# A change to a kernel

A Trainium2 kernel in raw Bass. Each change is traced through the code before it is run; then its result is given, and at the end why.

## The inputs

From the reference program:

~~~python
kernel_name = 'mk_audio_tower_d1_tok_aud1d1024_r4_db41bc'
~~~

The reference program's inputs, by name, type and shape:

~~~text
x: float32 [16, 2048]
L0_tok_W_h: float32 [32, 1024]
L0_tok_b_h: float32 [1024]
L0_tok_W_o: float32 [1024, 256]
L0_tok_b_o: float32 [256]
L0_tok_W_r: float32 [32, 256]
L0_tok_b_r: float32 [256]
L0_attn_ln_gamma: float32 [256]
L0_attn_ln_beta: float32 [256]
L0_attn_W_qkv: float32 [256, 768]
L0_attn_b_qkv: float32 [768]
L0_attn_W_proj: float32 [256, 256]
L0_attn_b_proj: float32 [256]
L0_ffn_clip_x: float32 [1]
L0_ffn_clip_down: float32 [1]
L0_ffn_w_gate: float32 [704, 256]
L0_ffn_w_up: float32 [704, 256]
L0_ffn_w_down: float32 [256, 704]
~~~

## The kernel

This version passes the check below. Parts that the changes do not touch are left out, as marked.

~~~python
from contextlib import ExitStack
import concourse.bass as bass
from concourse import mybir
F32 = mybir.dt.float32
F32R = mybir.dt.float32r
BF16 = mybir.dt.bfloat16
ALU = mybir.AluOpType
ACT = mybir.ActivationFunctionType
AX = mybir.AxisListType
P = 128
# ... lines 11 to 16 stand in the diff
    eng.wait_ge(sem, 1)
def ge(eng, sem, n):
    if not isinstance(n, int) or n > 0:
        eng.wait_ge(sem, n)
def audio_tower(nc, x, W_h, b_h, W_o, b_o, W_r, b_r, ln_gamma, ln_beta, W_qkv, b_qkv, W_proj, b_proj,
                clip_x, clip_down, w_gate, w_up, w_down, out):
    NB, L = x.shape
    NTOK, D = out.shape[1], out.shape[2]
    TL = L // NTOK
    DIN, MID = W_h.shape
    FF = w_gate.shape[0]
# ... lines 28 to 33 stand in the diff
    KC = D // P
    FC = -(-FF // P)
    FL = FF - (FC - 1) * P
    FP = FC * P
    V1 = DH + 1
    WIN = 4 * DH
    BH = 64 // DH
    NCOL = MC + 2 * KC + 4
    assert NTOK == P and DIN == 32 and TL == 16 and D == 2 * P and H == 16 and GT == 512 and NB == 16
    with ExitStack() as ctx:
# ... lines 44 to 46 left out
        def sem(name):
            return ctx.enter_context(nc.semaphore(name))
        bank = [ctx.enter_context(nc.psum_tensor(f"bank{i}", [P, 512], F32)) for i in range(8)]
        ident = sb("ident", [P, P])
        ident_bf = sb("ident_bf", [P, P], BF16)
        ones = sb("ones", [P, P])
        head_mask = sb("head_mask", [P, BH])
        minus_half = sb("minus_half", [P, GB])
        h = sb("h", [P, NB, D])
        bo_row = sb("bo_row", [P, D])
        br_row = sb("br_row", [P, D])
        bp_row = sb("bp_row", [P, D])
        wp = sb("wp", [P, KC, D])
        wg_q = sb("wg_q", [P, 2 * FC, D], BF16)
        wd_q = sb("wd_q", [P, KC, FP], BF16)
        wg_T = sb("wg_T", [P, KC, 2, FP], BF16)
        wd_T = sb("wd_T", [P, FC, D], BF16)
        w_max = sb("w_max", [P, 2 * FC + KC])
        w_scale = sb("w_scale", [P, 2 * FC + KC])
        w_inv = sb("w_inv", [P, 2 * FC + KC])
        wd_diag = sb("wd_diag", [P, KC, P])
        down_scale = sb("down_scale", [P, D])
        clips = sb("clips", [1, 2])
        clip_sig = sb("clip_sig", [1, 2])
        stats = sb("stats", [P, 6])
        mv = sb("mv", [P, GB, 2])
        var2 = sb("var2", [P, GB])
        rstd = sb("rstd", [P, GB])
# ... lines 75 to 79 left out
        gu_scale = sb("gu_scale", [P, 2, FC])
        out_scale = sb("out_scale", [P, D])
        def at(offset, name, shape, dt=F32):
            n = mybir.dt.size(dt)
            for s in shape[1:]:
                n *= s
            return nc.alloc_sbuf_tensor_at(name, shape, dt, offset=offset), offset + (n + 31) // 32 * 32
        base = (nc.sbuf_base + 31) // 32 * 32
        qk_all, o = at(base, "qk_all", [P, 4, NB * NTOK])
# ... lines 89 to 97 stand in the diff
        cols_raw, o = at(o, "cols_raw", [NCOL, P])
        cols, o = at(o, "cols", [P, NCOL])
        bh = cols[:, 0:MC]
        gamma = cols[:, MC:MC + KC]
        beta = cols[:, MC + KC:MC + 2 * KC]
        bqk_raw = cols[:, MC + 2 * KC:NCOL]
        wo_hi, o = at(o, "wo_hi", [P, MC, D], F32R)
        wo_lo, o = at(o, "wo_lo", [P, MC, D], F32R)
        wq_hi, o = at(o, "wq_hi", [P, KC, 3 * D], F32R)
        wq_lo, o = at(o, "wq_lo", [P, KC, 3 * D], F32R)
        beta_wide, o = at(o, "beta_wide", [P, KC, P])
# ... lines 109 to 140 stand in the diff
        row_sum, o = at(o, "row_sum", [P, H])
# ... lines 142 to 152 stand in the diff
        xq_T, o = at(o, "xq_T", [P, KC, NB * NTOK], BF16)
        sg = [None, None]
        hq = [None, None]
        y = [None, None]
        for i in range(2):
            sg[i], o = at(o, f"sg{i}", [P, GT])
            hq[i], o = at(o, f"hq{i}", [P, FC, GT], BF16)
            y[i], o = at(o, f"y{i}", [P, GB, D])
        hi_f, o = at(o, "hi_f", [P, FC, GT])
# ... lines 162 to 168 stand in the diff
        ld_wo = sem("ld_wo")
        ld_wq = sem("ld_wq")
        ld_wp = sem("ld_wp")
        ld_ffn = sem("ld_ffn")
        ld_clip = sem("ld_clip")
        zeroed = sem("zeroed")
# ... lines 175 to 177 left out
        xm_all_done = sem("xm_all_done")
        w_split = sem("w_split")
        bias_ready = sem("bias_ready")
        bias_done = sem("bias_done")
# ... lines 182 to 184 left out
        xm_done = sem("xm_done")
        hid_ready = sem("hid_ready")
        silu_done = sem("silu_done")
        hi_done = sem("hi_done")
        lo_vec = sem("lo_vec")
        lo_pool = sem("lo_pool")
        wo_done = sem("wo_done")
        h_done = sem("h_done")
        st_done = sem("st_done")
        mv_done = sem("mv_done")
        var_done = sem("var_done")
        rstd_done = sem("rstd_done")
        xn_done = sem("xn_done")
        xnT_ready = sem("xnT_ready")
        xTh_done = sem("xTh_done")
        xTl_done = sem("xTl_done")
        qkv_ready = sem("qkv_ready")
# ... lines 202 to 207 stand in the diff
        qk_hi_done = sem("qk_hi_done")
        qk_lo_done = sem("qk_lo_done")
        km_done = sem("km_done")
# ... lines 211 to 249 left out
        y_done = sem("y_done")
        st_out = [sem("st_out0"), sem("st_out1")]
        def row(v):
# ... lines 253 to 284 stand in the diff
            def store(g, p):
                sp.wait_ge(y_done, GB * (g + 1))
                sp.dma_start(out[bass.ds(g * GB, GB), :, :].rearrange("b n d -> n b d"), y[p][:])\
                    .then_inc(st_out[p], 16)
            with sp.Fori(0, NG // 2) as i:
                store(2 * i, 0)
                store(2 * i + 1, 1)
            for p in range(2):
                sp.wait_ge(st_out[p], 16 * (NG // 2))
        @block.scalar
        def _(act):
# ... lines 296 to 300 left out
            act.dma_start(wo_raw[:], W_o.rearrange("(m p) n -> p m n", p=P)).then_inc(ld_wo, 16)
            act.dma_start(bo_row[:], row(b_o)).then_inc(ld_wo, 16)
            act.dma_start(br_row[:], row(b_r)).then_inc(ld_wo, 16)
            act.dma_start(clips[:, 0:1], clip_x.rearrange("(a d) -> a d", a=1)).then_inc(ld_clip, 16)
            act.dma_start(clips[:, 1:2], clip_down.rearrange("(a d) -> a d", a=1)).then_inc(ld_clip, 16)
            act.wait_ge(ld_clip, 32)
            act.activation(clip_sig[:], clips[:], ACT.Sigmoid).then_inc(sig_done, 1)
            for i in range(NG):
# ... lines 309 to 348 stand in the diff
                act.activation(prob[:, u, :, :], prob[:, u, :, :], ACT.Exp, scale=SCALE).then_inc(exp_done, 1)
            def prob_out(b, u):
                t = 4 * b + u
                act.wait_ge(pT_ready, t + 1)
                ge(act, pv_done, t - 3)
                act.activation(prob_T[:, u, :], bank[4 + u % 2][:], ACT.Copy).then_inc(pT_done, 1)
            def cx_out(b):
                act.wait_ge(cxT_ready, b + 1)
                ge(act, proj_done, b)
                act.activation(flat(cx_T[:]), bank[7][:, 0:D], ACT.Copy).then_inc(cxT_done, 1)
            def attend(b, first=False, last=False):
# ... lines 360 to 407 left out
            def h_round(g):
                ge(act, hi_c_done, g)
                act.activation(hi_f[:], hT[:, :, bass.ds(g * GT, GT)], ACT.Copy, bias=MAGIC, scale=qsc[:, 1, 1:2])\
                    .then_inc(hi_f_done, 1)
            h_round(0)
            with act.Fori(1, NG) as g:
                h_round(g)
        @block.gpsimd
        def _(pool):
            pool.memset(ident[:], 0.0).then_inc(consts, 1)
            pool.memset(ones[:], 1.0).then_inc(consts, 1)
# ... lines 419 to 424 stand in the diff
            pool.wait_ge(consts, 8)
            pool.tensor_copy(ident_bf[:], ident[:]).then_inc(consts, 1)
            pool.wait_ge(ld_wq, 32)
            pool.wait_ge(cols_done, 1)
            for k in range(KC):
                pool.tensor_scalar(beta_wide[:, k, :], ones[:], beta[:, k:k + 1], 1.0, ALU.mult, ALU.mult)\
# ... lines 431 to 455 stand in the diff
                pool.wait_ge(ld_att[p], 16 * (turn + 1))
                pool.tensor_tensor(h[:, b, :], h[:, b, :], bp_row[:], ALU.add).then_inc(hb_done, 1)
                q, k = (qk[p][:, i:i + KC, :] for i in (0, KC))
                pool.tensor_scalar(qk_hi[p][:], q, 1.0, 1.0, ALU.mult, ALU.mult).then_inc(qk_hi_done, 1)
                pool.tensor_scalar(k_hi[p][:], k, 1.0, 1.0, ALU.mult, ALU.mult).then_inc(qk_hi_done, 1)
                pool.wait_ge(qk_hi_done, 2 * b + 2)
                pool.tensor_tensor(qk_lo[p][:, KC:2 * KC, :], k, k_hi[p][:].bitcast(F32), ALU.subtract)\
                    .then_inc(qk_lo_done, 1)
                pool.wait_ge(qk_lo_done, 2 * b + 1)
                pool.tensor_tensor(qk_lo[p][:, 0:KC, :], q, qk_hi[p][:].bitcast(F32), ALU.subtract)\
                    .then_inc(qk_lo_done, 1)
                for m in range(BH):
                    for km, raw in ((km_hi, k_hi[p][:]), (km_lo, qk_lo[p][:, KC:2 * KC, :])):
                        pool.tensor_scalar(km[p][:, :, m, :], raw.bitcast(F32), head_mask[:, m:m + 1], 1.0,
                                           ALU.mult, ALU.mult).then_inc(km_done, 1)
            def root(b, p):
                pool.wait_ge(var2_done, b + 1)
                ge(pool, xn2_done, b - 1)
                pool.tensor_tensor(rstd[:, p:p + 1], var2[:, p:p + 1], minus_half[:, 0:1], ALU.pow)\
# ... lines 475 to 481 stand in the diff
            for b in range(1, 4):
                row_parts(b + 2, b % 2, (b + 2) // 2)
                root(b - 1, 1 - b % 2)
            with pool.Fori(2, NB // 2 - 1) as i:
# ... lines 486 to 489 left out
            for b in range(NB - 3, NB):
                root(b, b % 2)
            def add_stream(g, p):
                for b in range(GB):
                    pool.wait_ge(y_mul, GB * g + b + 1)
                    pool.tensor_tensor(y[p][:, b, :], y[p][:, b, :], h[:, g * GB + b, :], ALU.add).then_inc(y_done, 1)
            with pool.Fori(0, NG // 2) as i:
# ... lines 497 to 499 left out
        def _(dve):
            dve.wait_ge(ld_x, 16)
            for s in (0, 2):
                dve.tensor_copy(x_stack[:, :, s, 0:TL], x_all[:]).then_inc(x_split, 1)
            for s in (1, 3):
                dve.wait_ge(x_split, s // 2 + 1)
                dve.tensor_tensor(x_stack[:, :, s, 0:TL], x_all[:], x_stack[:, :, s - 1, 0:TL].bitcast(F32),
# ... lines 507 to 522 stand in the diff
                ins = dve.tensor_scalar(wq_hi[:, k, :], wq_raw[:, k, :], gamma[:, k:k + 1], None, ALU.mult)
                ins.then_inc(wq_step, 1)
            for k in range(KC):
                dve.wait_ge(wq_step, k + 1)
                ins = dve.scalar_tensor_tensor(wq_lo[:, k, :], wq_raw[:, k, :], gamma[:, k:k + 1],
# ... lines 528 to 595 stand in the diff
                                  AX.X, ALU.max, apply_absolute_value=True).then_inc(wq_step, 1)
                dve.tensor_reduce(w_max[0:FL, (t + 1) * FC - 1:(t + 1) * FC], wg_raw[0:FL, (t + 1) * FC - 1, :],
                                  AX.X, ALU.max, apply_absolute_value=True).then_inc(wq_step, 1)
            dve.tensor_reduce(w_max[:, 2 * FC:], wd_raw[:, :, 0:FF], AX.X, ALU.max, apply_absolute_value=True)\
                .then_inc(wq_step, 1)
            dve.wait_ge(wq_step, KC + 6)
            dve.tensor_scalar(w_scale[:], w_max[:], 1.0 / QMAX, None, ALU.mult).then_inc(wq_step, 1)
            dve.wait_ge(wq_step, KC + 7)
            dve.reciprocal(w_inv[:], w_scale[:]).then_inc(wq_step, 1)
# ... lines 605 to 617 stand in the diff
                dve.wait_ge(scores_ready, 2 * b + u // 2 + 1)
                dve.tensor_reduce(row_max[:, u, :], s, AX.X, ALU.max).then_inc(max_done, 1)
                ge(dve, pT_ready, t - 3)
                dve.wait_ge(max_done, t + 1)
                dve.tensor_tensor(prob[:, u, :, :], s, row_max[:, u, :].rearrange("p (n a) -> p n a", a=1)
                                  .broadcast_to([P, BH, NTOK]), ALU.subtract).then_inc(sub_done, 1)
            def context(b):
                dve.wait_ge(pv_done, 4 * b + 4)
                c = bank[6][:, 0:H * V1].rearrange("p (h d) -> p h d", h=H)
                dve.tensor_scalar_max(row_sum[:].rearrange("p (h a) -> p h a", a=1), c[:, :, DH:V1], 1e-12)\
# ... lines 628 to 632 left out
                dve.tensor_tensor(cx[:], c[:, :, 0:DH], row_rcp[:].rearrange("p (h a) -> p h a", a=1)
                                  .broadcast_to([P, H, DH]), ALU.mult).then_inc(cx_done, 1)
            def stream2(b, p):
                dve.wait_ge(proj_done, b + 1)
                dve.wait_ge(hb_done, b + 1)
                dve.tensor_tensor(h[:, b, :], bank[7][:, D:2 * D], h[:, b, :], ALU.add).then_inc(h2_done, 1)
# ... lines 639 to 725 left out
            def h_quantise(g, p):
# ... lines 727 to 731 left out
                dve.tensor_scalar(hq[p][:], hi_c[:], QMAX, None, ALU.min).then_inc(hq_done, 1)
            def scale_out(g, p, k):
                for b in range(GB):
                    dve.wait_ge(down_ready, GB * g + b + 1)
                    ge(dve, st_out[p], 16 * k)
                    dve.tensor_tensor(y[p][:, b, :], bank[b][:, 0:D], out_scale[:], ALU.mult).then_inc(y_mul, 1)
            h_quantise(0, 0)
            h_quantise(1, 1)
            for g in range(NG):
                scale_out(g, g % 2, g // 2)
                if g + 2 < NG:
                    h_quantise(g + 2, g % 2)
        @block.tensor
        def _(pe):
            pe.wait_ge(x_split, 4)
            pe.wait_ge(consts, 8)
            for i in range(NG):
                for b in range(GB):
                    ins = pe.transpose(bank[2 + i][:, b * P:(b + 1) * P],
                                       x_stack[:, i * GB + b, :, :].bitcast(F32).rearrange("p s t -> p (s t)"), ident[:])
# ... lines 752 to 852 stand in the diff
                    pe.wait_ge(km_done, 2 * BH * (b + 1))
                for i, (q, k) in enumerate(((qk_hi[p][:, c], km_hi[p]), (qk_hi[p][:, c], km_lo[p]),
                                            (qk_lo[p][:, c], km_hi[p]))):
                    for r in range(2):
                        rows = slice(64 * r, 64 * (r + 1))
                        ins = pe.matmul(bank[2 * c + r][:], q[rows, :],
                                        k[rows, c, :, :].rearrange("p m t -> p (m t)"), start=(i == 0), stop=(i == 2))
                ins.then_inc(scores_ready, 1)
            def turn(b, u):
# ... lines 862 to 864 left out
                for n in range(BH):
                    ins = pe.transpose(bank[4 + u % 2][:, n * P:(n + 1) * P], prob[:, u, n, :], ident[:])
                ins.then_inc(pT_ready, 1)
            def weigh(b, u):
# ... lines 869 to 871 left out
                for n in range(BH):
                    head = BH * u + n
                    ins = pe.matmul(bank[6][:, head * V1:head * V1 + WIN], prob_T[:, u, n * P:(n + 1) * P],
                                    v_flat[:, bass.ds(b * H * V1 + head * V1, WIN)], start=True, stop=True)
                ins.then_inc(pv_done, 1)
            def turn_context(b):
                pe.wait_ge(cx_done, b + 1)
                ge(pe, h2_done, b)
                for k in range(KC):
                    ins = pe.transpose(bank[7][:, k * P:(k + 1) * P],
# ... lines 882 to 985 left out
~~~

## The check

Each version is built for the chip and then run in the instruction-level simulator with its race detector on. The run must end, and the outputs must be finite and agree with the reference within bounds. A version can fail by a data race, a semaphore race, a deadlock, NaN or inf, wrong values, a read of memory that it has not written, or a refusal by the build. The simulator fills memory that was never written with NaN and refuses most reads of bytes that still belong to an earlier tile.

## Change 1, to the kernel above

~~~diff
--- before.py
+++ after.py
@@ -11,6 +11,7 @@
 MAGIC = 12582912.0
 QMAX = 127.0
 EPS = 1e-5
+TB = 2
 GB = 4
 LO_ON_VECTOR = (2, 5, 7)
 def met(eng, sem):
@@ -28,6 +29,8 @@
     DH = 16
     H = D // DH
     SCALE = float(DH) ** -0.5
+    TG = NB // TB
+    TT = TB * NTOK
     NG = NB // GB
     GT = GB * NTOK
     MC = MID // P
@@ -89,9 +92,18 @@
         v_flat, o = at(o, "v_flat", [P, NB * H * V1 + WIN - V1])
         v_all = v_flat[:, 0:NB * H * V1].rearrange("p (b h d) -> p b h d", b=NB, h=H)
         end_a = o
-        x_all, o = at(end_a, "x_all", [P, NB, TL])
+        hid_hi = [None, None]
+        hid_lo = [None, None]
+        pair_at = [end_a, None, None]
+        for i in range(2):
+            hid_hi[i], o = at(pair_at[i], f"hid_hi{i}", [P, MC, TT], F32R)
+            hid_lo[i], pair_at[i + 1] = at(o, f"hid_lo{i}", [P, MC, TT], F32R)
+        rest = pair_at[2]
+        x_all, o = at(rest, "x_all", [P, NB, TL])
         xm_all, o = at(o, "xm_all", [P, NB * NTOK], F32R)
-        xm, o = at(o, "xm", [P, GT], F32R)
+        xm = [None, None]
+        for i in range(2):
+            xm[i], o = at(o, f"xm{i}", [P, TT], F32R)
         wh, o = at(o, "wh", [P, MID], F32R)
         wr, o = at(o, "wr", [P, D], F32R)
         wr_raw, o = at(o, "wr_raw", [P, D])
@@ -109,32 +121,35 @@
         bqk, o = at(o, "bqk", [P, 4])
         bv_raw, o = at(o, "bv_raw", [P, D])
         bv_row, o = at(o, "bv_row", [P, D])
-        hid, o = at(o, "hid", [P, MC, GT])
-        hid_hi, o = at(o, "hid_hi", [P, MC, GT], F32R)
-        hid_lo, after_lo = at(o, "hid_lo", [P, MC, GT], F32R)
-        wo_raw, o = at(o, "wo_raw", [P, MC, D])
+        hid, o = at(o, "hid", [P, MC, TT])
+        xn, o = at(o, "xn", [P, TB, D])
+        xT_hi, o = at(o, "xT_hi", [P, KC, TT], F32R)
+        xT_lo, o = at(o, "xT_lo", [P, KC, TT], F32R)
+        wg_raw, o = at(o, "wg_raw", [P, 2 * FC, D])
+        wd_raw, o = at(o, "wd_raw", [P, KC, FP])
+        assert o <= nc.sbuf_usable_end, (o, nc.sbuf_usable_end)
+        x_stack, o = at(pair_at[1], "x_stack", [P, NB, 4, DIN], F32R)
+        wh_raw, o = at(o, "wh_raw", [P, MID])
+        assert o <= pair_at[2]
+        wo_raw, o = at(end_a - P * 64 - P * 48, "wo_raw", [P, MC, D])
         wq_raw, o = at(o, "wq_raw", [P, KC, 3 * D])
-        xn, o = at(after_lo, "xn", [P, GB, D])
-        xT_hi, o = at(o, "xT_hi", [P, KC, GT], F32R)
-        xT_lo, end_b = at(o, "xT_lo", [P, KC, GT], F32R)
-        x_stack, o = at(after_lo, "x_stack", [P, NB, 4, DIN], F32R)
-        wh_raw, o = at(o, "wh_raw", [P, MID])
-        assert o <= end_b and end_b <= nc.sbuf_usable_end, (end_b, nc.sbuf_usable_end)
-        xn2, o = at(end_a, "xn2", [P, NB, D])
-        end_xn2 = o
+        assert o <= end_a
         qk = [None, None]
+        k_hi = [None, None]
         qk_hi = [None, None]
-        k_hi = [None, None]
         qk_lo = [None, None]
         km_hi = [None, None]
         km_lo = [None, None]
         for i in range(2):
-            qk[i], o = at(o, f"qk{i}", [P, 2 * KC, NTOK])
+            qk[i], o = at(pair_at[i], f"qk{i}", [P, 2 * KC, NTOK])
             k_hi[i], o = at(o, f"k_hi{i}", [P, KC, NTOK], F32R)
             qk_hi[i], o = at(o, f"qk_hi{i}", [P, KC, NTOK], F32R)
             qk_lo[i], o = at(o, f"qk_lo{i}", [P, 2 * KC, NTOK], F32R)
             km_hi[i], o = at(o, f"km_hi{i}", [P, KC, BH, NTOK], F32R)
             km_lo[i], o = at(o, f"km_lo{i}", [P, KC, BH, NTOK], F32R)
+            assert o <= pair_at[i + 1]
+        xn2, o = at(rest, "xn2", [P, NB, D])
+        end_xn2 = o
         prob, o = at(o, "prob", [P, 4, BH, NTOK])
         prob_T, o = at(o, "prob_T", [P, 4, BH * NTOK])
         row_max, o = at(o, "row_max", [P, 4, BH])
@@ -142,11 +157,9 @@
         row_rcp, o = at(o, "row_rcp", [P, H])
         cx, o = at(o, "cx", [P, H, DH])
         cx_T, o = at(o, "cx_T", [P, KC, NTOK])
-        wg_raw, o = at(o, "wg_raw", [P, 2 * FC, D])
-        wd_raw, o = at(o, "wd_raw", [P, KC, FP])
         assert o <= nc.sbuf_usable_end
         hT, o = at(base, "hT", [P, FC, NB * NTOK])
-        assert o <= end_a
+        assert o <= rest
         xi_f, o = at(end_xn2, "xi_f", [P, GB, D])
         xi_c, o = at(o, "xi_c", [P, GB, D], BF16)
         xi, o = at(o, "xi", [P, GB, D], BF16)
@@ -162,7 +175,8 @@
         hi_c, o = at(o, "hi_c", [P, FC, GT], BF16)
         assert o <= nc.sbuf_usable_end
         ld_x = sem("ld_x")
-        ld_w1 = sem("ld_w1")
+        ld_wh = sem("ld_wh")
+        ld_wr = sem("ld_wr")
         ld_cols = sem("ld_cols")
         cols_ready = sem("cols_ready")
         cols_done = sem("cols_done")
@@ -202,6 +216,8 @@
         qk_done = sem("qk_done")
         v_done = sem("v_done")
         wq_step = sem("wq_step")
+        w_round = sem("w_round")
+        w_int = sem("w_int")
         wT_ready = sem("wT_ready")
         wT_done = sem("wT_done")
         ld_att = [sem("ld_att0"), sem("ld_att1")]
@@ -253,32 +269,38 @@
             return v.rearrange("(a d) -> a d", a=1).broadcast_to([P, v.shape[0]])
         def flat(ap):
             return ap.rearrange("p a b -> p (a b)")
+        HALF = MC // 2
         LO_POOL = [m for m in range(MC) if m not in LO_ON_VECTOR]
+        WS_INV = KC + 8
         NV, NP_ = len(LO_ON_VECTOR), len(LO_POOL)
         block = ctx.enter_context(nc.Block())
         @block.sync
         def _(sp):
             sp.dma_start(x_all[:], x.rearrange("b (n t) -> n b t", t=TL)).then_inc(ld_x, 16)
             for i in range(4):
-                sp.dma_start(wh_raw[DIN * i:DIN * (i + 1), :], W_h).then_inc(ld_w1, 16)
-                sp.dma_start(wr_raw[DIN * i:DIN * (i + 1), :], W_r).then_inc(ld_w1, 16)
+                sp.dma_start(wh_raw[DIN * i:DIN * (i + 1), :], W_h).then_inc(ld_wh, 16)
+            for i in range(4):
+                sp.dma_start(wr_raw[DIN * i:DIN * (i + 1), :], W_r).then_inc(ld_wr, 16)
             sp.dma_start(wq_raw[:], W_qkv.rearrange("(k p) n -> p k n", p=P)).then_inc(ld_wq, 16)
             sp.dma_start(bv_raw[:], row(b_qkv[2 * D:3 * D])).then_inc(ld_wq, 16)
-            sp.dma_start(bp_row[:], row(b_proj)).then_inc(ld_wp, 16)
-            sp.dma_start(wp[:], W_proj.rearrange("(k p) n -> p k n", p=P)).then_inc(ld_wp, 16)
-            sp.wait_ge(qk_done, 4 * NG)
-            sp.wait_ge(v_done, 2 * NG)
-            sp.wait_ge(zeroed, 1)
             for t, w in enumerate((w_gate, w_up)):
                 sp.dma_start(wg_raw[:, t * FC:(t + 1) * FC - 1, :],
                              w[0:(FC - 1) * P, :].rearrange("(c p) d -> p c d", p=P)).then_inc(ld_ffn, 16)
+            sp.wait_ge(zeroed, 2)
+            for t, w in enumerate((w_gate, w_up)):
                 sp.dma_start(wg_raw[0:FL, (t + 1) * FC - 1, :], w[(FC - 1) * P:FF, :]).then_inc(ld_ffn, 16)
             sp.dma_start(wd_raw[:, :, 0:FF], w_down.rearrange("(k p) f -> p k f", p=P)).then_inc(ld_ffn, 16)
+            sp.dma_start(bp_row[:], row(b_proj)).then_inc(ld_wp, 16)
+            sp.dma_start(wp[:], W_proj.rearrange("(k p) n -> p k n", p=P)).then_inc(ld_wp, 16)
             def load(b, p):
                 ge(sp, km_done, 2 * BH * (b - 1))
                 sp.dma_start(qk[p][:], qk_all[:, :, bass.ds(b * NTOK, NTOK)]).then_inc(ld_att[p], 16)
+            sp.wait_ge(qk_done, 4)
+            sp.wait_ge(wo_done, NB - TB)
             load(0, 0)
+            sp.wait_ge(wo_done, NB)
             load(1, 1)
+            sp.wait_ge(qk_done, 4 * TG)
             with sp.Fori(1, NB // 2) as i:
                 load(2 * i, 0)
                 load(2 * i + 1, 1)
@@ -309,40 +331,58 @@
                 act.wait_ge(xT_ready, i + 1)
                 act.activation(xm_all[:, i * GT:(i + 1) * GT], bank[2 + i][:], ACT.Copy).then_inc(xm_all_done, 1)
             act.wait_ge(cols_done, 1)
-            def hidden(g):
-                ge(act, wo_done, GB * g)
-                ge(act, xm_all_done, g + 1)
-                act.activation(xm[:], xm_all[:, bass.ds(g * GT, GT)], ACT.Copy).then_inc(xm_done, 1)
-                for m in range(MC):
+            def silus(g, ms):
+                for m in ms:
                     act.wait_ge(hid_ready, MC * g + m + 1)
                     if m in LO_ON_VECTOR:
                         ge(act, lo_vec, NV * (g - 1) + LO_ON_VECTOR.index(m) + 1)
                     else:
                         ge(act, lo_pool, NP_ * (g - 1) + LO_POOL.index(m) + 1)
-                    act.activation(hid[:, m, :], bank[m % 2][:], ACT.Silu, bias=bh[:, m:m + 1]).then_inc(silu_done, 1)
+                    act.activation(hid[:, m, :], bank[m % 2][:, 0:TT], ACT.Silu, bias=bh[:, m:m + 1])\
+                        .then_inc(silu_done, 1)
+            def tokens(g, p):
+                ge(act, wo_done, TB * (g - 1))
+                act.activation(xm[p][:], xm_all[:, bass.ds(g * TT, TT)], ACT.Copy).then_inc(xm_done, 1)
+            def xT_out(g):
+                act.wait_ge(xnT_ready, g + 1)
+                act.activation(flat(xT_hi[:]), bank[4][:], ACT.Copy).then_inc(xTh_done, 1)
             def qk_out(g):
-                for k in range(KC):
-                    act.wait_ge(xnT_ready, KC * g + k + 1)
-                    act.activation(xT_hi[:, k, :], bank[4 + k][:], ACT.Copy).then_inc(xTh_done, 1)
                 for j in range(4):
-                    act.wait_ge(qkv_ready, 6 * g + j + 1)
-                    act.activation(qk_all[:, j, bass.ds(g * GT, GT)], bank[6 + j % 2][:], ACT.Identity,
+                    act.wait_ge(qkv_ready, 5 * g + j + 1)
+                    act.activation(qk_all[:, j, bass.ds(g * TT, TT)], bank[5 + j % 2][:, 0:TT], ACT.Identity,
                                    bias=bqk[:, j:j + 1]).then_inc(qk_done, 1)
-            hidden(0)
+            def step(g, p, first=False):
+                silus(g + 1, range(HALF))
+                tokens(g + 1, 1 - p)
+                if not first:
+                    xT_out(g - 1)
+                silus(g + 1, range(HALF, MC))
+                if not first:
+                    qk_out(g - 1)
+            silus(0, range(MC))
+            tokens(0, 0)
+            step(0, 0, first=True)
             act.wait_ge(bias_done, 2)
-            with act.Fori(1, NG) as g:
-                hidden(g)
-                qk_out(g - 1)
-            qk_out(NG - 1)
+            with act.Fori(1, TG - 2, 2) as g:
+                step(g, 1)
+                step(g + 1, 0)
             flat_g = wg_T[:].rearrange("p k t f -> p (k t f)")
             flat_d = flat(wd_T[:])
-            for i in range(5):
+            def w_out(i):
                 act.wait_ge(wT_ready, i + 1)
                 n = 1024 if i != 4 else 512
                 dst = flat_g[:, 1024 * i:1024 * i + n] if i < 3 else flat_d[:, 1024 * (i - 3):1024 * (i - 3) + n]
-                act.activation(dst, bank[i][:].bitcast(BF16)[:, 0:n], ACT.Copy).then_inc(wT_done, 1)
+                act.activation(dst, bank[i % 2][:].bitcast(BF16)[:, 0:n], ACT.Copy).then_inc(wT_done, 1)
+            for i in range(3):
+                w_out(i)
+            xT_out(TG - 2)
+            for i in range(3, 5):
+                w_out(i)
             act.wait_ge(wT_ready, 6)
-            act.activation(down_scale[:], bank[5][:, 0:D], ACT.Copy).then_inc(wT_done, 1)
+            act.activation(down_scale[:], bank[1][:, 0:D], ACT.Copy).then_inc(wT_done, 1)
+            qk_out(TG - 2)
+            xT_out(TG - 1)
+            qk_out(TG - 1)
             def exps(b, u):
                 t = 4 * b + u
                 act.wait_ge(sub_done, t + 1)
@@ -419,6 +459,8 @@
             pool.memset(minus_half[:], -0.5).then_inc(consts, 1)
             for s in range(4):
                 pool.memset(x_stack[:, :, s, TL:DIN].bitcast(F32), 1.0 - s % 2).then_inc(consts, 1)
+            pool.memset(wg_raw[:].rearrange("p (t c) d -> p t c d", t=2)[:, :, FC - 1, :], 0.0).then_inc(zeroed, 1)
+            pool.memset(wd_raw[:, :, FF:FP], 0.0).then_inc(zeroed, 1)
             pool.wait_ge(consts, 1)
             pool.affine_select(out=ident[:], in_=ident[:], compare_op=ALU.not_equal, fill=1.0, base=0,
                                pattern=[[-1, P]], channel_multiplier=1).then_inc(consts, 1)
@@ -431,25 +473,36 @@
                     .then_inc(beta_done, 1)
             pool.wait_ge(ld_wo, 48)
             pool.tensor_tensor(bo_row[:], bo_row[:], br_row[:], ALU.add).then_inc(orow_done, 1)
-            def token(g):
-                for m in LO_POOL:
-                    pool.wait_ge(hi_done, MC * g + m + 1)
-                    pool.tensor_tensor(hid_lo[:, m, :], hid[:, m, :], hid_hi[:, m, :].bitcast(F32), ALU.subtract)\
-                        .then_inc(lo_pool, 1)
-                for b in range(GB):
-                    pool.wait_ge(var_done, GB * g + b + 1)
-                    ge(pool, xn_done, GB * (g - 1) + b + 1)
-                    pool.tensor_tensor(rstd[:, b:b + 1], var2[:, b:b + 1], minus_half[:, 0:1], ALU.pow)\
-                        .then_inc(rstd_done, 1)
-            pool.wait_ge(w_split, 7)
-            pool.wait_ge(bias_ready, 2)
-            token(0)
-            with pool.Fori(1, NG) as g:
-                token(g)
-            pool.wait_ge(qk_done, 4 * NG)
-            pool.wait_ge(v_done, 2 * NG)
-            pool.memset(wg_raw[:].rearrange("p (t c) d -> p t c d", t=2)[:, :, FC - 1, :], 0.0).then_inc(zeroed, 1)
-            pool.memset(wd_raw[:, :, FF:FP], 0.0).then_inc(zeroed, 1)
+            def lows(g, ms, p):
+                for m in ms:
+                    if m in LO_POOL:
+                        pool.wait_ge(hi_done, MC * g + m + 1)
+                        pool.tensor_tensor(hid_lo[p][:, m, :], hid[:, m, :], hid_hi[p][:, m, :].bitcast(F32),
+                                           ALU.subtract).then_inc(lo_pool, 1)
+            def token_root(g, b):
+                pool.wait_ge(var_done, TB * g + b + 1)
+                ge(pool, xn_done, TB * (g - 1) + b + 1)
+                pool.tensor_tensor(rstd[:, b:b + 1], var2[:, b:b + 1], minus_half[:, 0:1], ALU.pow)\
+                    .then_inc(rstd_done, 1)
+            def step(g, p):
+                lows(g + 1, range(HALF), 1 - p)
+                token_root(g, 0)
+                lows(g + 1, range(HALF, MC), 1 - p)
+                token_root(g, 1)
+            lows(0, range(MC), 0)
+            step(0, 0)
+            pool.wait_ge(wq_step, WS_INV)
+            for c in range(2 * FC):
+                pool.tensor_scalar(wg_raw[:, c, :], wg_raw[:, c, :], w_inv[:, c:c + 1], MAGIC, ALU.mult, ALU.add)\
+                    .then_inc(w_round, 1)
+            for k in range(KC):
+                pool.tensor_scalar(wd_raw[:, k, :], wd_raw[:, k, :], w_inv[:, 2 * FC + k:2 * FC + k + 1], MAGIC,
+                                   ALU.mult, ALU.add).then_inc(w_round, 1)
+            with pool.Fori(1, TG - 2, 2) as g:
+                step(g, 1)
+                step(g + 1, 0)
+            token_root(TG - 1, 0)
+            token_root(TG - 1, 1)
             def row_parts(b, p, turn):
                 met(pool, consts)
                 ge(pool, scores_ready, 2 * b - 2)
@@ -475,7 +528,7 @@
                     .then_inc(rstd2_done, 1)
             pool.wait_ge(ld_wp, 32)
             pool.wait_ge(xn_done, NB)
-            pool.wait_ge(qk_done, 4 * NG)
+            pool.wait_ge(wo_done, NB)
             row_parts(0, 0, 0)
             row_parts(1, 1, 0)
             row_parts(2, 0, 1)
@@ -507,16 +560,63 @@
                                   ALU.subtract).then_inc(x_split, 1)
             dve.wait_ge(cols_ready, 1)
             dve.tensor_copy(cols[:], bank[6][:, 0:NCOL]).then_inc(cols_done, 1)
-            dve.wait_ge(ld_w1, 128)
-            dve.tensor_copy(wh[:], wh_raw[:]).then_inc(w_split, 1)
-            dve.tensor_copy(wr[:], wr_raw[:]).then_inc(w_split, 1)
-            dve.wait_ge(w_split, 2)
-            for w, raw in ((wh, wh_raw), (wr, wr_raw)):
+            for i, (ld, w, raw) in enumerate(((ld_wh, wh, wh_raw), (ld_wr, wr, wr_raw))):
+                dve.wait_ge(ld, 64)
+                dve.tensor_copy(w[:], raw[:]).then_inc(w_split, 1)
+                dve.wait_ge(w_split, 2 * i + 1)
                 dve.tensor_tensor(w[64:P, :], raw[64:P, :], w[64:P, :].bitcast(F32), ALU.subtract).then_inc(w_split, 1)
             dve.wait_ge(ld_wo, 48)
             dve.tensor_copy(wo_hi[:], wo_raw[:]).then_inc(w_split, 1)
             dve.wait_ge(w_split, 5)
             dve.tensor_tensor(wo_lo[:], wo_raw[:], wo_hi[:].bitcast(F32), ALU.subtract).then_inc(w_split, 1)
+            def split(g, ms, p):
+                for m in ms:
+                    dve.wait_ge(silu_done, MC * g + m + 1)
+                    ge(dve, wo_done, TB * (g - 1))
+                    dve.tensor_copy(hid_hi[p][:, m, :], hid[:, m, :]).then_inc(hi_done, 1)
+                    if m in LO_ON_VECTOR:
+                        dve.wait_ge(hi_done, MC * g + m + 1)
+                        dve.tensor_tensor(hid_lo[p][:, m, :], hid[:, m, :], hid_hi[p][:, m, :].bitcast(F32),
+                                          ALU.subtract).then_inc(lo_vec, 1)
+            def xT_rest(g):
+                dve.wait_ge(xTh_done, g + 1)
+                dve.tensor_tensor(flat(xT_lo[:]), bank[4][:], flat(xT_hi[:]).bitcast(F32), ALU.subtract)\
+                    .then_inc(xTl_done, 1)
+            def v_out(g):
+                dve.wait_ge(qkv_ready, 5 * g + 5)
+                dve.tensor_tensor(v_all[:, bass.ds(g * TB, TB), :, 0:DH],
+                                  bank[7][:].rearrange("p (b h d) -> p b h d", b=TB, h=H),
+                                  bv_row[:].rearrange("p (a h d) -> p a h d", a=1, h=H).broadcast_to([P, TB, H, DH]),
+                                  ALU.add).then_inc(v_done, 1)
+            def normalise(g, b):
+                dve.wait_ge(rstd_done, TB * g + b + 1)
+                ge(dve, xnT_ready, g)
+                dve.tensor_scalar(xn[:, b, :], h[:, g * TB + b, :], mv[:, b, 0:1], rstd[:, b:b + 1],
+                                  ALU.subtract, ALU.mult).then_inc(xn_done, 1)
+            def stream(g, b):
+                n = TB * g + b + 1
+                dve.wait_ge(wo_done, n)
+                ge(dve, xn_done, n - TB)
+                dve.tensor_tensor(h[:, g * TB + b, :], bank[2 + b][:, 0:D], bo_row[:], ALU.add).then_inc(h_done, 1)
+                met(dve, cols_done)
+                dve.wait_ge(h_done, n)
+                dve.bn_stats(stats[:], h[:, g * TB + b, :]).then_inc(st_done, 1)
+                met(dve, cols_done)
+                dve.wait_ge(st_done, n)
+                dve.bn_aggr(mv[:, b, :], stats[:]).then_inc(mv_done, 1)
+                dve.wait_ge(mv_done, n)
+                dve.tensor_scalar(var2[:, b:b + 1], mv[:, b, 1:2], 1.0 + EPS, EPS * EPS, ALU.mult, ALU.add)\
+                    .then_inc(var_done, 1)
+            def step(g, p):
+                split(g + 1, range(HALF), 1 - p)
+                stream(g, 0)
+                xT_rest(g - 1)
+                split(g + 1, range(HALF, MC), 1 - p)
+                normalise(g, 0)
+                stream(g, 1)
+                normalise(g, 1)
+                v_out(g - 1)
+            split(0, range(MC), 0)
             dve.wait_ge(ld_wq, 32)
             dve.wait_ge(cols_done, 1)
             for k in range(KC):
@@ -528,68 +628,27 @@
                                                wq_hi[:, k, :].bitcast(F32), ALU.mult, ALU.subtract)
             ins.then_inc(w_split, 1)
             dve.wait_ge(bias_ready, 2)
-            dve.tensor_tensor(bqk[:], bank[0][:, 0:4], bqk_raw[:], ALU.add).then_inc(bias_done, 1)
-            dve.tensor_tensor(bv_row[:], bank[1][:, 0:D], bv_raw[:], ALU.add).then_inc(bias_done, 1)
+            dve.tensor_tensor(bqk[:], bank[6][:, 0:4], bqk_raw[:], ALU.add).then_inc(bias_done, 1)
+            dve.tensor_tensor(bv_row[:], bank[7][:, 0:D], bv_raw[:], ALU.add).then_inc(bias_done, 1)
             dve.wait_ge(consts, 8)
             for m in range(BH):
                 dve.tensor_reduce(head_mask[:, m:m + 1],
                                   ident[:].rearrange("p (j m d) -> p m j d", m=BH, d=DH)[:, m, :, :],
                                   AX.XY, ALU.add).then_inc(bias_done, 1)
-            dve.memset(v_all[:, :, :, DH:V1], 1.0).then_inc(bias_done, 1)
+            dve.wait_ge(w_split, 7)
+            dve.memset(v_all[:, :, :, DH:V1], 1.0).then_inc(v_done, 1)
             dve.memset(v_flat[:, NB * H * V1:], 0.0).then_inc(bias_done, 1)
-            dve.wait_ge(bias_done, 4 + BH)
-            def split(g):
-                for m in range(MC):
-                    dve.wait_ge(silu_done, MC * g + m + 1)
-                    ge(dve, wo_done, GB * g)
-                    dve.tensor_copy(hid_hi[:, m, :], hid[:, m, :]).then_inc(hi_done, 1)
-                    if m in LO_ON_VECTOR:
-                        dve.wait_ge(hi_done, MC * g + m + 1)
-                        dve.tensor_tensor(hid_lo[:, m, :], hid[:, m, :], hid_hi[:, m, :].bitcast(F32), ALU.subtract)\
-                            .then_inc(lo_vec, 1)
-            def qkv_out(g):
-                for k in range(KC):
-                    dve.wait_ge(xTh_done, KC * g + k + 1)
-                    dve.tensor_tensor(xT_lo[:, k, :], bank[4 + k][:], xT_hi[:, k, :].bitcast(F32), ALU.subtract)\
-                        .then_inc(xTl_done, 1)
-                for i in range(2):
-                    dve.wait_ge(qkv_ready, 6 * g + 4 + i + 1)
-                    dve.tensor_tensor(v_all[:, bass.ds(g * GB + 2 * i, 2), :, 0:DH],
-                                      bank[6 + i][:].rearrange("p (b h d) -> p b h d", b=2, h=H),
-                                      bv_row[:].rearrange("p (a h d) -> p a h d", a=1, h=H).broadcast_to([P, 2, H, DH]),
-                                      ALU.add).then_inc(v_done, 1)
-            def normalise(g, b):
-                dve.wait_ge(rstd_done, GB * g + b + 1)
-                ge(dve, xnT_ready, KC * g)
-                dve.tensor_scalar(xn[:, b, :], h[:, g * GB + b, :], mv[:, b, 0:1], rstd[:, b:b + 1],
-                                  ALU.subtract, ALU.mult).then_inc(xn_done, 1)
-            def stream(g):
-                for b in range(GB):
-                    dve.wait_ge(wo_done, GB * g + b + 1)
-                    dve.tensor_tensor(h[:, g * GB + b, :], bank[2 + b % 2][:, 0:D], bo_row[:], ALU.add).then_inc(h_done, 1)
-                    met(dve, cols_done)
-                    dve.wait_ge(h_done, GB * g + b + 1)
-                    dve.bn_stats(stats[:], h[:, g * GB + b, :]).then_inc(st_done, 1)
-                    met(dve, cols_done)
-                    dve.wait_ge(st_done, GB * g + b + 1)
-                    dve.bn_aggr(mv[:, b, :], stats[:]).then_inc(mv_done, 1)
-                    dve.wait_ge(mv_done, GB * g + b + 1)
-                    dve.tensor_scalar(var2[:, b:b + 1], mv[:, b, 1:2], 1.0 + EPS, EPS * EPS, ALU.mult, ALU.add)\
-                        .then_inc(var_done, 1)
-                    if b:
-                        normalise(g, b - 1)
-                normalise(g, GB - 1)
+            dve.wait_ge(bias_done, 3 + BH)
+            dve.wait_ge(v_done, 1)
+            split(1, range(HALF), 1)
             dve.wait_ge(orow_done, 1)
-            split(0)
-            stream(0)
-            with dve.Fori(1, NG) as g:
-                split(g)
-                qkv_out(g - 1)
-                stream(g)
-            qkv_out(NG - 1)
+            stream(0, 0)
+            split(1, range(HALF, MC), 1)
+            normalise(0, 0)
+            stream(0, 1)
+            normalise(0, 1)
+            dve.memset(w_max[:], QMAX).then_inc(wq_step, 1)
             dve.wait_ge(ld_ffn, 80)
-            dve.wait_ge(zeroed, 2)
-            dve.memset(w_max[:], QMAX).then_inc(wq_step, 1)
             dve.wait_ge(wq_step, KC + 1)
             for t in range(2):
                 dve.tensor_reduce(w_max[:, t * FC:(t + 1) * FC - 1], wg_raw[:, t * FC:(t + 1) * FC - 1, :],
@@ -605,13 +664,20 @@
             for k in range(KC):
                 dve.tensor_scalar(wd_diag[:, k, :], ident[:], w_scale[:, 2 * FC + k:2 * FC + k + 1], None, ALU.mult)\
                     .then_inc(wq_step, 1)
-            dve.wait_ge(wq_step, KC + 8)
-            for raw, lo, n, w in ((wg_raw, 0, 2 * FC, D), (wd_raw, 2 * FC, KC, FP)):
-                dve.tensor_tensor(raw[:], raw[:], w_inv[:, lo:lo + n].rearrange("p (c a) -> p c a", a=1)
-                                  .broadcast_to([P, n, w]), ALU.mult).then_inc(wq_step, 1)
-            for i, (raw, q) in enumerate(((wg_raw, wg_q), (wd_raw, wd_q))):
-                dve.wait_ge(wq_step, KC + 11 + i)
-                dve.tensor_scalar(q[:], raw[:], MAGIC, MAGIC, ALU.add, ALU.subtract).then_inc(wq_step, 1)
+            with dve.Fori(1, TG - 2, 2) as g:
+                step(g, 1)
+                step(g + 1, 0)
+            dve.wait_ge(w_round, 2 * FC + KC)
+            dve.tensor_scalar(wg_q[:], wg_raw[:], MAGIC, None, ALU.subtract).then_inc(w_int, 1)
+            dve.tensor_scalar(wd_q[:], wd_raw[:], MAGIC, None, ALU.subtract).then_inc(w_int, 1)
+            stream(TG - 1, 0)
+            xT_rest(TG - 2)
+            normalise(TG - 1, 0)
+            stream(TG - 1, 1)
+            normalise(TG - 1, 1)
+            v_out(TG - 2)
+            xT_rest(TG - 1)
+            v_out(TG - 1)
             def soften(b, u):
                 t = 4 * b + u
                 s = bank[u][:].rearrange("p (n k) -> p n k", n=BH)
@@ -752,101 +818,125 @@
                 ins.then_inc(xT_ready, 1)
             pe.wait_ge(ld_cols, 64)
             pe.transpose(bank[6][:, 0:NCOL], cols_raw[:], ident[0:NCOL, 0:NCOL]).then_inc(cols_ready, 1)
+            def hidden(g, m):
+                ge(pe, silu_done, MC * g + m - 1)
+                pe.matmul(bank[m % 2][:, 0:TT], wh[:, m * P:(m + 1) * P], xm_all[:, bass.ds(g * TT, TT)],
+                          start=True, stop=True).then_inc(hid_ready, 1)
+            def token_out(g, b, p, ahead=True):
+                o, tok = bank[2 + b][:, 0:D], slice(b * P, (b + 1) * P)
+                if b == 0:
+                    pe.wait_ge(xm_done, g + 1)
+                ge(pe, h_done, TB * (g - 1) + b + 1)
+                pe.matmul(o, xm[p][:, tok], wr[:], start=True, stop=False)
+                for m in range(MC):
+                    if b == 0:
+                        pe.wait_ge(hi_done, MC * g + m + 1)
+                    pe.matmul(o, hid_hi[p][:, m, tok], wo_hi[:, m, :], start=False, stop=False)
+                    pe.matmul(o, hid_hi[p][:, m, tok], wo_lo[:, m, :], start=False, stop=False)
+                    if ahead and m in (1, 4, 7):
+                        hidden(g + 1, HALF * b + m // 3)
+                for m in range(MC):
+                    if b == 0 and m in LO_ON_VECTOR:
+                        pe.wait_ge(lo_vec, NV * g + LO_ON_VECTOR.index(m) + 1)
+                    elif b == 0:
+                        pe.wait_ge(lo_pool, NP_ * g + LO_POOL.index(m) + 1)
+                    ins = pe.matmul(o, hid_lo[p][:, m, tok], wo_hi[:, m, :], start=False, stop=(m == MC - 1))
+                    if m == MC - 1:
+                        ins.then_inc(wo_done, 1)
+                    if ahead and m == 5:
+                        hidden(g + 1, HALF * b + 3)
+            def turn_stream(g):
+                pe.wait_ge(xn_done, TB * (g + 1))
+                for k in range(KC):
+                    for b in range(TB):
+                        i = k * TB + b
+                        ins = pe.transpose(bank[4][:, i * P:(i + 1) * P], xn[:, b, k * P:(k + 1) * P], ident[:])
+                ins.then_inc(xnT_ready, 1)
+            def qkv(g):
+                pe.wait_ge(xTh_done, g + 1)
+                for j in range(4):
+                    if j >= 2:
+                        pe.wait_ge(qk_done, 4 * g + j - 1)
+                    cols = slice(j * P, (j + 1) * P)
+                    o = bank[5 + j % 2][:, 0:TT]
+                    for k in range(KC):
+                        pe.matmul(o, wq_hi[:, k, cols], xT_hi[:, k, :], start=(k == 0), stop=False)
+                        pe.matmul(o, wq_lo[:, k, cols], xT_hi[:, k, :], start=False, stop=False)
+                    if j == 0:
+                        pe.wait_ge(xTl_done, g + 1)
+                    for k in range(KC):
+                        ins = pe.matmul(o, wq_hi[:, k, cols], xT_lo[:, k, :], start=False, stop=(k == KC - 1))
+                    ins.then_inc(qkv_ready, 1)
+                pe.wait_ge(v_done, g + 1)
+                for b in range(TB):
+                    o, tok = bank[7][:, b * D:(b + 1) * D], slice(b * P, (b + 1) * P)
+                    n = 0
+                    for k in range(KC):
+                        for xa, wa in ((xT_hi, wq_hi), (xT_hi, wq_lo), (xT_lo, wq_hi)):
+                            ins = pe.matmul(o, xa[:, k, tok], wa[:, k, 2 * D:3 * D], start=(n == 0), stop=(n == 5))
+                            n += 1
+                ins.then_inc(qkv_ready, 1)
+                pe.wait_ge(qk_done, 4 * g + 4)
+            def step(g, p):
+                token_out(g, 0, p)
+                turn_stream(g - 1)
+                token_out(g, 1, p)
+                qkv(g - 1)
+            pe.wait_ge(w_split, 2)
+            pe.wait_ge(xm_all_done, 1)
+            for m in range(MC):
+                hidden(0, m)
             pe.wait_ge(cols_done, 1)
             pe.wait_ge(ld_wq, 32)
             for j in range(4):
                 for k in range(KC):
-                    ins = pe.matmul(bank[0][:, j:j + 1], wq_raw[:, k, j * P:(j + 1) * P], beta[:, k:k + 1],
+                    ins = pe.matmul(bank[6][:, j:j + 1], wq_raw[:, k, j * P:(j + 1) * P], beta[:, k:k + 1],
                                     start=(k == 0), stop=(k == KC - 1))
             ins.then_inc(bias_ready, 1)
             pe.wait_ge(beta_done, KC)
             for k in range(KC):
-                ins = pe.matmul(bank[1][:, 0:D], beta_wide[:, k, :], wq_raw[:, k, 2 * D:3 * D],
+                ins = pe.matmul(bank[7][:, 0:D], beta_wide[:, k, :], wq_raw[:, k, 2 * D:3 * D],
                                 start=(k == 0), stop=(k == KC - 1))
             ins.then_inc(bias_ready, 1)
-            def hidden(g):
-                pe.wait_ge(xm_done, g + 1)
-                for m in range(MC):
-                    ge(pe, silu_done, MC * g + m - 1)
-                    pe.matmul(bank[m % 2][:], wh[:, m * P:(m + 1) * P], xm[:], start=True, stop=True)\
-                        .then_inc(hid_ready, 1)
-            def token_out(g):
-                for b in range(GB):
-                    o, tok = bank[2 + b % 2][:, 0:D], slice(b * P, (b + 1) * P)
-                    ge(pe, h_done, GB * g + b - 1)
-                    pe.matmul(o, xm[:, tok], wr[:], start=True, stop=False)
-                    for m in range(MC):
-                        if b == 0:
-                            pe.wait_ge(hi_done, MC * g + m + 1)
-                        pe.matmul(o, hid_hi[:, m, tok], wo_hi[:, m, :], start=False, stop=False)
-                        pe.matmul(o, hid_hi[:, m, tok], wo_lo[:, m, :], start=False, stop=False)
-                    for m in range(MC):
-                        if b == 0 and m in LO_ON_VECTOR:
-                            pe.wait_ge(lo_vec, NV * g + LO_ON_VECTOR.index(m) + 1)
-                        elif b == 0:
-                            pe.wait_ge(lo_pool, NP_ * g + LO_POOL.index(m) + 1)
-                        ins = pe.matmul(o, hid_lo[:, m, tok], wo_hi[:, m, :], start=False, stop=(m == MC - 1))
-                    ins.then_inc(wo_done, 1)
-            def qkv(g):
-                pe.wait_ge(xn_done, GB * (g + 1))
-                for k in range(KC):
-                    for b in range(GB):
-                        ins = pe.transpose(bank[4 + k][:, b * P:(b + 1) * P], xn[:, b, k * P:(k + 1) * P], ident[:])
-                    ins.then_inc(xnT_ready, 1)
-                pe.wait_ge(xTh_done, KC * (g + 1))
-                for j in range(4):
-                    if j >= 2:
-                        pe.wait_ge(qk_done, 4 * g + j - 1)
-                    cols = slice(j * P, (j + 1) * P)
-                    o = bank[6 + j % 2][:]
-                    for k in range(KC):
-                        pe.matmul(o, wq_hi[:, k, cols], xT_hi[:, k, :], start=(k == 0), stop=False)
-                        pe.matmul(o, wq_lo[:, k, cols], xT_hi[:, k, :], start=False, stop=False)
-                    for k in range(KC):
-                        if j == 0:
-                            pe.wait_ge(xTl_done, KC * g + k + 1)
-                        ins = pe.matmul(o, wq_hi[:, k, cols], xT_lo[:, k, :], start=False, stop=(k == KC - 1))
-                    ins.then_inc(qkv_ready, 1)
-                for i in range(2):
-                    pe.wait_ge(qk_done, 4 * g + 3 + i)
-                    for b in range(2 * i, 2 * i + 2):
-                        o, tok = bank[6 + i][:, (b % 2) * D:(b % 2 + 1) * D], slice(b * P, (b + 1) * P)
-                        n = 0
-                        for k in range(KC):
-                            for xa, wa in ((xT_hi, wq_hi), (xT_hi, wq_lo), (xT_lo, wq_hi)):
-                                ins = pe.matmul(o, xa[:, k, tok], wa[:, k, 2 * D:3 * D], start=(n == 0), stop=(n == 5))
-                                n += 1
-                    ins.then_inc(qkv_ready, 1)
-            pe.wait_ge(w_split, 4)
+            pe.wait_ge(xm_all_done, NG)
+            token_out(0, 0, 0)
+            token_out(0, 1, 0)
             pe.wait_ge(bias_done, 2)
-            hidden(0)
-            pe.wait_ge(xm_all_done, NG)
-            token_out(0)
-            with pe.Fori(1, NG) as g:
-                hidden(g)
-                qkv(g - 1)
-                token_out(g)
-                pe.wait_ge(v_done, 2 * g)
-            qkv(NG - 1)
+            with pe.Fori(1, TG - 2, 2) as g:
+                step(g, 1)
+                step(g + 1, 0)
+            def turn_weights(i):
+                o = bank[i % 2][:].bitcast(BF16)
+                if i >= 2:
+                    pe.wait_ge(wT_done, i - 1)
+                if i < 3:
+                    for s in range(8):
+                        k, c = divmod(8 * i + s, 2 * FC)
+                        ins = pe.transpose(o[:, s * P:(s + 1) * P], wg_q[:, c, k * P:(k + 1) * P], ident_bf[:])
+                else:
+                    for s in range(min(8, FC * KC - 8 * (i - 3))):
+                        c, k = divmod(8 * (i - 3) + s, KC)
+                        ins = pe.transpose(o[:, s * P:(s + 1) * P], wd_q[:, k, c * P:(c + 1) * P], ident_bf[:])
+                ins.then_inc(wT_ready, 1)
+            token_out(TG - 1, 0, 1, ahead=False)
             pe.wait_ge(consts, 9)
-            pe.wait_ge(wq_step, KC + 13)
-            for i in range(KC * 2 * FC):
-                k, c = divmod(i, 2 * FC)
-                ins = pe.transpose(bank[i // 8][:].bitcast(BF16)[:, (i % 8) * P:(i % 8 + 1) * P],
-                                   wg_q[:, c, k * P:(k + 1) * P], ident_bf[:])
-                if i % 8 == 7:
-                    ins.then_inc(wT_ready, 1)
-            pe.wait_ge(wq_step, KC + 14)
-            for i in range(FC * KC):
-                c, k = divmod(i, KC)
-                ins = pe.transpose(bank[3 + i // 8][:].bitcast(BF16)[:, (i % 8) * P:(i % 8 + 1) * P],
-                                   wd_q[:, k, c * P:(c + 1) * P], ident_bf[:])
-                if i in (7, FC * KC - 1):
-                    ins.then_inc(wT_ready, 1)
+            pe.wait_ge(w_int, 2)
+            turn_weights(0)
+            turn_weights(1)
+            turn_stream(TG - 2)
+            turn_weights(2)
+            token_out(TG - 1, 1, 1, ahead=False)
+            turn_weights(3)
+            turn_weights(4)
+            pe.wait_ge(wT_done, 4)
             for k in range(KC):
-                ins = pe.matmul(bank[5][:, k * P:(k + 1) * P], ones[:], wd_diag[:, k, :], start=True, stop=True)
+                ins = pe.matmul(bank[1][:, k * P:(k + 1) * P], ones[:], wd_diag[:, k, :], start=True, stop=True)
             ins.then_inc(wT_ready, 1)
+            qkv(TG - 2)
+            turn_stream(TG - 1)
+            qkv(TG - 1)
             pe.wait_ge(wT_done, 6)
+            pe.wait_ge(v_done, TG + 1)
             def scores(b, p, c):
                 ge(pe, sub_done, 4 * b + 2 * c - 2)
                 if c == 0:
~~~

### Trace

1. Hunks in order.
 - Constants: TB=2, TG=8, TT=256; the first phase now goes in 8 groups of two batches.
 - Layout: `hid_hi/hid_lo` pairs at `pair_at[0..2]`; `xm` pair; `x_stack`, `wh_raw` over pair 1; `wo_raw`, `wq_raw` ending below `end_a`; `qk..km_lo` over the pairs; `xn2` at `rest`; `wg_raw`, `wd_raw` after `xT_lo`.
 - Semaphores: `ld_wh`, `ld_wr`, `w_round`, `w_int`; `zeroed` moved early.
 - SP: early FFN loads, load(0), load(1) gated on `wo_done`.
 - ACT: `silus`, `tokens`, `xT_out`, `qk_out`, `w_out`.
 - Pool: `lows`, `token_root`, rounding of weights.
 - DVE: split/stream/normalise/xT_rest/v_out, `w_int`.
 - PE: `hidden` interleaved, banks 0-1 hidden, 2-3 token out, 4 transposes, 5-6 qk, 7 v; weights turned through banks 0-1.

2. Sizes. hid_hi is 8*256*4 = 8192 B if MC = 8 (HALF=4 and `m in (1, 4, 7)` giving m//3 = 0,1,2, plus 3, fit MC=8). A pair half is 16384 B. x_stack is 16*4*32*4 = 8192 B; wh_raw 1024*4 = 4096 B; 12288 < 16384. The qk set: qk 2048, k_hi 1024, qk_hi 1024, qk_lo 2048, km_hi 2*4*128*4 = 4096, km_lo 4096: 14336 < 16384. wo_raw is 8192 B and wq_raw 2*768*4 = 6144 B, 14336 in all; the start is end_a - 64*128 - 48*128 = end_a - 14336, so the assert holds with equality. v_flat is (16*272+64-17)*4 = 17596 B, rounded to 17600, so both lie in v_flat.

3. Does v_flat get written while wo_raw/wq_raw are read? The range covers v_flat bytes 3264..17600. First writers are the `v_all` memset and the `v_flat` tail memset on DVE. Readers: DVE wo/wq splits (`dve.wait_ge(w_split, 7)` before the memset), PE bias matmuls reading `wq_raw` (`dve.wait_ge(bias_ready, 2)`), Pool none. w_split: wh 2, wr 2, wo_hi 1, wo_lo 1, wq_lo 1 = 7; wq_lo's k=0 instruction carries no increment, but the k=1 one behind it on the strict-FIFO queue does. The ordering of k=0 completion is as in the passing text, and DVE is the engine that then writes. Closed by the wait at 7.

4. x_stack over pair 1. Writers of hid_hi[1]: DVE split(1, ..., 1); of hid_lo[1]: the same split for m in `LO_ON_VECTOR`, Pool lows(1, ..., 1) for the others. Readers of x_stack: PE transposes (`xT_ready`) and DVE's subtract (`x_split`, waited by PE at 4). split(1) waits silu_done 9, whose hidden(1,0) stands in token_out(0,0), after `pe.wait_ge(xm_all_done, NG)`, which follows ACT reading xT_ready 4. wh_raw is read by DVE in the wr/wh loop, w_split 2 waited by PE. Closed through that chain. Pool memsets of x_stack are consts, waited by PE at 8.

5. Early wg_raw loads. Pool zeroes the last chunk (`zeroed` 1) and wd tail (2). SP loads chunks 0..FC-2 before zeroing: disjoint. The partial rows go after `sp.wait_ge(zeroed, 2)`. What lies under wg_raw? It follows xT_lo; nothing else phase-A is placed there in the printed lines, and cols_raw etc. sit before. Phase-B buffers above end_xn2 (prob, prob_T, row_max, cx) and xn2 itself may overlap: xn2 = 16384 B from rest. rest region holds x_all 1024, xm_all 8192, xm 2048, wh 4096, wr 1024, and so on. xn2's first write comes after root in attention, after everything on DVE; PE's xm_all, wh reads end earlier than token_out(7). prob's first write is DVE soften(0,0), after `scores_ready`, behind PE's qkv(TG-1) and `wT_done 6`. wg_raw readers are Pool/DVE only, finished by w_int. Closed by the `scores_ready` wait, behind PE's qkv(TG-1) and `wT_done 6`.

6. Pool: does `dve.wait_ge(ld_ffn, 80)` cover all? Loads: 2+2+1 = 5, 80. DVE reduces; wq_step: KC from wq_hi, memset +1 = KC+1, 4 reduces +1 = KC+6, w_scale KC+7, reciprocal KC+8, diag after, two more. Pool waits `WS_INV = KC + 8`. Can another increment meet it? diag increments come after the reciprocal on DVE in order; the code's printed wait before diag: diag reads w_scale at KC+7, already waited. KC+8 counts could be met by a diag increment only if it completes before reciprocal; a FIFO engine completes in order by the pages' strict FIFO wording. Total counts earlier: `wq_step` waits in the wq_lo loop go to KC. Fine.

7. w_max rows: w_max for wd uses `2*FC:`. Unwritten rows of the last chunk hold QMAX, scale 1. Pool rounding: wg_raw*w_inv+MAGIC in F32, then DVE subtracts MAGIC into BF16: integers to 127, exact. `wg_raw[:, c, :]` reads all D and rows; the zeroed ones give MAGIC, then 0. wd_q 0:FP likewise. Pool computes F32 between its two ops and so does the output; the store rounds to nearest in either case.

8. Does wg_raw in Pool race with DVE reductions? `wq_step` KC+8 lies after `dve.wait_ge(wq_step, KC + 6)`. w_round total 2*FC+KC; 2*FC = 12 or thereabouts: turn_weights' 8*3 = 24 = KC*2*FC gives FC=6; FC*KC = 12, 8+4. w_out: 1024 three times, 1024+512. Agrees. wd_T: 6*256 = 1536. Good.

9. Loop trips. Fori(1, TG-2, 2) = g in 1,3,5; steps 1..6. ACT: step(g) does silus(g+1): up to 7. tokens(g+1,1-p): up to 7, p: step(1,1) writes xm[0] for group 2; PE token_out(2,...,0) reads xm[0]. tokens(g) waits wo_done 2(g-1): xm[p] last read by group g-2, done at TB*(g-1). Right. step 6: p=0, xm[1] for 7. Epilogue token_out(7,·,1). xT_out(g-1): 0..5 then 6, 7. Right.

10. ACT/PE cycle. PE step(1): token_out(1,0,1) needs hi_done 16, lo of group 1, wo; xm_done 2. hidden(2,0..3) inside. ACT step(1): silus(2,0..3) needs hid_ready, lo_vec NV*1+..., lo of group 1 (hid WAR). Those come from DVE split(1) already done, Pool lows(1). tokens(2): wo_done 2 (group 0). xT_out(0): xnT_ready 1, from turn_stream(0) after token_out(1,0), needing xn_done 2: DVE normalise(0,1). Fine. silus(2,4..7): hidden(2,4) in token_out(1,1). DVE step(1): split(2,0..3): silu, wo_done 2; stream(1,0): wo_done 3; xT_rest(0): xTh_done 1; split(2,4..7) needs silus of token_out(1,1), which needs no DVE besides h_done TB*0+2 = 2: stream(0,1) done. hidden(2,4): silu_done 16+4-1=19: hidden(2,3)'s predecessor. Good. normalise(1,0): rstd_done 3, xnT_ready 1. Pool lows(2, half), root(1,0): var_done 3. Pool lows(2,4..7) before token_root(1,1): fine. normalise(1,1) needs wo_done 4. v_out(0): qkv_ready 5: PE qkv(0) after token_out(1,1): needs xTl_done 1, qk_done from ACT after silus(2,4..7). ACT waits nothing from DVE v_out. PE `v_done g+1`: the memset gives 1. No cycle.

11. First group. PE hidden(0,0..7) needs silu_done m-1: ACT silus(0,·) waits `lo_pool NP_*(−1)+…`, non-positive, skipped. Bank 0-1 hidden; xT transposes banks 2-5, cols bank 6. `pe.wait_ge(xm_all_done, 1)` covers only the first GT columns of xm_all, groups 0 and 1, banks unaffected. ACT evacuates all four before silus. Bias uses bank 6 after `cols_done` 1, bank 7. token_out(0,0) writes bank 2 after `xm_all_done, NG`. wr: `w_split, 2` on PE covers only wh; does token_out read wr and wo_hi ordered? hi_done wait 1: split(0,...) on DVE comes after wo_lo, with its increment later on the same queue. But the first matmul in token_out, `pe.matmul(o, xm[p][:, tok], wr[:]...)`, precedes hi_done 1. It waits xm_done 1 only: ACT tokens(0,0) after silus(0, all). silus need hid_ready only, skipping lo waits for g=0. So is wr (w_split 4) ordered? Other waits on PE before it: x_split 4 and cols_done (DVE, before), consts 8, ld_cols 64, ld_wq 32, silu_done in hidden(0, m), beta_done KC, xm_all_done 1 and NG. beta_done: Pool waits ld_wq, cols_done, nothing of w_split.

12. Test through ACT: silus(0), m=0..7, write hid[m]; the lo index for g=0 is NV*(-1)+index+1 ≤ 0, skipped. tokens(0): wo_done -2 skipped. So nothing between DVE's `wr` writes (third and fourth w_split increments) and PE's read of `wr`. Old code waited `w_split, 4` in PE. The wr writes need ld_wr 64. Could a chain arise from ld_wq? DMA ld_wq completion is not DVE completion. hid_ready comes after w_split 2. So no edge exists, only timing.

13. Remaining: load(0,0) writes pair 0 after wo_done 14, when group 6 (pair 0) is done; Pool row_parts waits wo_done 16. hid_lo readers by PE only; Pool lows(7) precede. `qk_done, 4` gives qk_all group 0 columns 0..255, both loads' source. km_done gate old. Bank 7 attention after v_done TG+1 = 9: 1+8. Bank 4: turn_stream(g) overwrites after xTl_done, which qkv(g-1) waited; the epilogue turn_stream(7) follows qkv(6). All close.

14. Weighing. Riskiest and unclosed: PE reading `wr` with no wait on w_split 4. In the trace the actual time usually finds wr written long before, so a NaN or stale read is less likely than the race detector's report of an unordered DVE write and PE read. That is certain wherever DVE has written `wr` before the read, if the detector goes by ordering. The forecast is a data race on `wr`.

Verdict before the run: it fails with a data race (chance of passing: 15 in 100).

### Result

The version failed with a data race.

~~~text
RaceCondition: Single-core race (core 0)
READ(wr_60) without proper synchronization with prior op WRITE(wr_60) which is DVE instruction #8, but this READ is only synchronized with DVE instructions through #7.
Prior Instruction I-1331 : DVE TensorCopy wait:S[ld_wr]>=64 out=[dt.float32r@wr_60_set:[[256, 128], [1, 256]]] in=[dt.float32@wr_raw_61_set:[[256, 128], [1, 256]]]  update:S[w_split]++1
Current Instruction I-2339 :  PE Matmult wait:S[xm_done]>=1 out=[dt.float32@bank2_set:[[512, 128], [1, 256]]] in=[dt.float32r@wr_60_set:[[256, 128], [1, 256]], dt.float32r@xm0_57_set:[[256, 128], [1, 128]]] start_tensor_calc=True stop_tensor_calc=False tile_size=(128, 128) tile_position=(0, 0) 
~~~

## Trying a fix

Step 11 found it. WRITE(wr_60), DVE instruction #8, is the wr copy; the PE Matmult I-2339 waits only for `xm_done` and is ordered through #7. A repair must order PE behind both wr writes, so it needs `w_split` 4 before `token_out(0, 0, 0)`.

~~~diff
--- before.py
+++ after.py
@@ -900,4 +900,5 @@
             ins.then_inc(bias_ready, 1)
             pe.wait_ge(xm_all_done, NG)
+            pe.wait_ge(w_split, 4)
             token_out(0, 0, 0)
             token_out(0, 1, 0)
~~~

Count 4 covers the copy and the subtraction into `wr`, and later `w_split` increments follow them on DVE. `wo_hi` and `wo_lo` are covered by `hi_done`. DVE reaches count 4 without needing `token_out`, so no cycle arises, and the early `hidden(0, m)` matmuls keep their wait at 2. The remaining risk is a second fault hidden by this one, most likely in the overlaid layout or in left-out lines; the printed edges appear to close. Chance of passing: 82 in 100.

The patched version passed the check.

The pass confirms the missing `w_split` edge; the patched version was not run on a chip. The patch cures the fault with no more order than needed: count 4 is the second `wr` write. It gives up no part of the change, since `hidden(0, m)` keeps its earlier wait.

## Why change 1 failed

The rule comes from the Trainium skill's overview of the architecture: engines have their own instruction streams and synchronise only through semaphores, so a PE read of `wr` needs a wait that covers DVE's last write of it. Before the change `pe.wait_ge(w_split, 4)` did this for `wh` and `wr` together.

On a chip nothing holds PE back if DVE is late, so PE could multiply by unwritten or unsplit `wr`.

The trace in hindsight. Steps 11 and 12 decided it. The recounts of 7 for `w_split`, KC+8 for `wq_step` and 9 for `v_done` agree with the code. Step 7 asserts how Pool rounds its store without a printed line. Step 2's MC = 8 and step 8's FC = 6 were inferred from other printed lines. The pass of the patched version settles the doubts about overlaid buffers and cyclic waits for this simulator only.

To carry over. When a change splits or lowers a combined semaphore wait, list each buffer the old count covered and find, for its first read on the waiting engine, a wait that still reaches its last write. An engine's first-trip waits with counts of zero or less carry no order.
